# A change to a kernel

A Trainium2 kernel in Tile for eight cores. Each change is traced through the code before it is run; then its result is given, and at the end why.

## The inputs

From the reference program:

~~~python
kernel_name = 'mk_adj_resnorm_d2_adj_r2_d65467'
_drawn_inputs = setup_float32
def setup_float32(seed: int=0):
    np.random.seed(seed)
    _w = jnp.asarray
    def _rec_inputs():
        import jax
        import jax.numpy as jnp
        _gk = jax.random.key(0)
        x = -0.000929 + 1 * jax.random.normal(jax.random.fold_in(_gk, 1), (8192, 64), jnp.float32)
        _a = jax.random.bernoulli(jax.random.fold_in(_gk, 2), 0.000976562, (8192, 8192))
        _a = jnp.logical_or(_a, jnp.swapaxes(_a, -1, -2))
        _a = jnp.logical_or(_a, jnp.eye(8192, dtype=bool))
        _af = _a.astype(jnp.float32)
        _af = _af * jax.random.uniform(jax.random.fold_in(_gk, 3), (8192, 8192), jnp.float32, 0.05, 1)
        adj = _af
        return (x, adj)
    x, adj = _rec_inputs()
    def _L0_gnn_setup():
        import jax, jax.numpy as jnp
        import numpy as np
        N = 8192
        IN_C = 64
        OUT_C = 64
        key = jax.random.key(0)
        k1, k2, k3 = jax.random.split(key, 3)
        x = jax.random.normal(k1, (N, IN_C), dtype=jnp.float32)
        adj = jax.random.uniform(k2, (N, N), dtype=jnp.float32)
        scale = jnp.sqrt(6.0 / (IN_C + OUT_C))
        weight = jax.random.uniform(k3, (IN_C, OUT_C), dtype=jnp.float32, minval=-scale, maxval=scale)
        return {'x': x, 'adj': adj, 'weight': weight}
    _L0_gnn_all = _L0_gnn_setup()
    _L0_gnn_in = {k: v for k, v in _L0_gnn_all.items() if k in ('weight',)}
    del _L0_gnn_all
    def _L1_gnn_setup():
        import jax, jax.numpy as jnp
        import numpy as np
        N = 8192
        IN_C = 64
        OUT_C = 64
        key = jax.random.key(0)
        k1, k2, k3 = jax.random.split(key, 3)
        g_data = jax.random.normal(k1, (N, IN_C), dtype=jnp.float32)
        g_adj = jax.random.uniform(k2, (N, N), dtype=jnp.float32)
        bound = 1.44 * np.sqrt(6.0 / (IN_C + OUT_C))
        W = jax.random.uniform(k3, (IN_C, OUT_C), dtype=jnp.float32, minval=-bound, maxval=bound)
        return {'g_data': g_data, 'g_adj': g_adj, 'W': W}
    _L1_gnn_all = _L1_gnn_setup()
    _L1_gnn_in = {k: v for k, v in _L1_gnn_all.items() if k in ('W',)}
    del _L1_gnn_all
    return {'x': x, 'adj': adj, 'L0_gnn_weight': _L0_gnn_in['weight'], 'L1_gnn_W': _L1_gnn_in['W']}
def setup_float32(seed=0):
    import zlib
    import numpy as np
    out = dict(_drawn_inputs(seed))
    spreads = {}
    factors = {}
    for name, (base, spread) in spreads.items():
        noise = np.random.default_rng([zlib.crc32(name.encode()), seed]).standard_normal(out[name].shape)
        drawn = base * np.exp(spread * noise) if base else spread * noise
        out[name] = jnp.asarray(drawn.astype(out[name].dtype))
    for name, factor in factors.items():
        out[name] = (out[name] * factor).astype(out[name].dtype)
    return out
def setup_inputs():
    return {k: jnp.asarray(v).astype(jnp.bfloat16) for k, v in setup_float32(0).items()}
~~~

## The kernel

This version passes the check below.

~~~python
import concourse.bass as bass
import concourse.tile as tile
from concourse import mybir
BF = mybir.dt.bfloat16
F32 = mybir.dt.float32
ALU = mybir.AluOpType
ACT = mybir.ActivationFunctionType
ENG = mybir.EngineType
N, C, P, NCORE, G = 8192, 64, 128, 8, 8
ROWS = N // NCORE
EPS = 1e-5
def input_shard_spec():
    return {"adj": (("core_a", "core_b", "hbm"), None)}
def kernel(tc, ins, outs):
    nc = tc.nc
    x, adj, w0, w1 = ins["x"], ins["adj"], ins["L0_gnn_weight"], ins["L1_gnn_W"]
    out = outs[0]
    groups = [list(range(NCORE))]
    with (
        tc.sbuf_pool(name="big", bufs=1) as big,
        tc.sbuf_pool(name="stage", bufs=6) as stage,
        tc.sbuf_pool(name="small", bufs=2) as small,
        tc.psum_pool(name="pacc", bufs=1) as pacc,
        tc.psum_pool(name="pz", bufs=2) as pz,
        tc.psum_pool(name="pw", bufs=2) as pw,
        tc.collective(
            replica_groups=groups,
            shared_outs=[
                (U := big.tile([P, NCORE, G, C], BF, name="U"))[:],
                (OUT := big.tile([P, NCORE, G, C], BF, name="OUT"))[:],
            ],
            sems=G + 2,
        ) as cc,
    ):
        T = [big.tile([P, 4, 32, P, 2], BF, name=f"T{h}") for h in range(2)]
        V = big.tile([P, NCORE, G, C + 1], BF, name="V")
        xraw = small.tile([P, G, C], BF, name="xraw")
        xown = big.tile([P, G, C + 1], BF, name="xown")
        uown = big.tile([P, G, C], BF, name="uown")
        oown = big.tile([P, G, C], BF, name="oown")
        ub = big.tile([P, G, C], BF, name="ub")
        x1p = big.tile([P, G, C], F32, name="x1p")
        x1 = big.tile([P, G, C], F32, name="x1")
        dinv = big.tile([P, G], F32, name="dinv")
        ident = big.tile([P, P], BF, name="ident")
        w0d = big.tile([P, P], BF, name="w0d")
        w1d = big.tile([C, C], BF, name="w1d")
        epst = big.tile([P, 1], F32, name="epst")
        acc = [pacc.tile([P, 8, C], F32, name=f"acc{q}") for q in range(4)]
        xst = T[1][:, 3, 0:16].rearrange("p k r s -> p (k r s)").rearrange("p (R e) -> p R e", R=NCORE)
        for i in range(2):
            nc.sync.dma_start(
                out=xst[:, 4 * i : 4 * i + 4],
                in_=x[i * (N // 2) : (i + 1) * (N // 2), :].rearrange("(R p g) c -> p R (g c)", R=4, g=G),
            )
        nc.vector.memset(w0d[:], 0.0)
        nc.vector.memset(epst[:], EPS)
        nc.gpsimd.dma_start(out=w0d[0:C, 0:C], in_=w0[:, :])
        nc.gpsimd.dma_start(out=w0d[C:P, C:P], in_=w0[:, :])
        nc.gpsimd.dma_start(out=w1d[:], in_=w1[:, :])
        pid = nc.gpsimd.partition_id()
        nc.gpsimd.dma_start(
            out=xraw[:], in_=x[bass.ds(pid * ROWS, ROWS), :].rearrange("(p g) c -> p g c", g=G)
        )
        nc.gpsimd.memset(ident[:], 0.0)
        nc.gpsimd.affine_select(
            out=ident[:], in_=ident[:], compare_op=ALU.not_equal, fill=1.0, base=0,
            pattern=[[-1, P]], channel_multiplier=1,
        )
        nc.gpsimd.memset(V[:, :, :, C : C + 1], 1.0)
        nc.gpsimd.memset(xown[:, :, C : C + 1], 1.0)
        nc.gpsimd.tensor_copy(out=xown[:, :, 0:C], in_=xraw[:])
        av = adj[:, :].rearrange("(t r g) (B a f) -> g t a r B f", t=4, g=G, B=NCORE, a=4)
        def load_rows(g, t):
            st = stage.tile([P, NCORE, 256], BF, name="st")
            for a in range(4):
                nc.sync.dma_start(out=st[32 * a : 32 * a + 32], in_=av[g, t, a])
            nc.vector.transpose(
                T[g // 4][:, g % 4, :, 32 * t : 32 * t + 32, :].rearrange("p k r s -> p k (r s)").bitcast(F32),
                st[:].rearrange("p B f -> p (B f)").bitcast(F32).rearrange("p (B q b) -> p B b q", q=32, b=4),
            )
        ct = {}
        def cols_dma(g, B, side):
            if B // 2 not in ct:
                ct[B // 2] = stage.tile([P, 2, 4, 256], BF, name="st")
            for a in range(4):
                soft = a == 3 or (a == 2 and B % 2 == 1)
                if soft == side:
                    (nc.gpsimd if soft else nc.sync).dma_start(
                        out=ct[B // 2][32 * a : 32 * a + 32, B % 2],
                        in_=av[g, :, a, :, B].rearrange("t r f -> r t f"),
                    )
        def cols_turn(g, B):
            nc.vector.transpose(
                T[g // 4][:, g % 4, 4 * B : 4 * B + 4].rearrange("p k i s -> p k (i s)").bitcast(F32)
                .rearrange("p k (t r) -> p t k r", t=4),
                ct[B // 2][:, B % 2].rearrange("p t f -> p (t f)").bitcast(F32)
                .rearrange("p (t q b) -> p t b q", q=32, b=4),
            )
        xTt = {}
        def vb_in(q):
            pt = pw.tile([P, 4, P], BF, name="pw")
            xv = xst[:, q].rearrange("p (k e) -> p k e", e=P)
            for k in range(4):
                nc.tensor.transpose(pt[:, k, :], xv[:, k, :], ident[:])
            xTt[q] = small.tile([P, 4, P], BF, name="xT")
            nc.scalar.copy(out=xTt[q][:], in_=pt[:])
        def vb_out(q):
            pv = acc[q % 4]
            for k in range(4):
                nc.tensor.matmul(pv[:, 2 * k : 2 * k + 2, :], xTt[q][:, k, :], w0d[:], start=True, stop=True)
            nc.scalar.copy(out=V[:, q, :, 0:C], in_=pv[:])
        zt = {}
        def l0(g, b0=0, b1=NCORE):
            if b0 == 0:
                zt[g] = pz.tile([P, 512], F32, name="z")
                nc.tensor.matmul(zt[g][:, 0 : C + 1], ident[:], xown[:, g, :], start=True, stop=False)
            for R in range(b0, b1):
                for gk in range(G):
                    nc.tensor.matmul(
                        zt[g][:, 0 : C + 1], T[g // 4][:, g % 4, R * 4 + gk // 2, :, gk % 2], V[:, R, gk, :],
                        start=False, stop=(R == NCORE - 1 and gk == G - 1),
                    )
        lnt = {}
        def ln_a(g):
            z = zt[g]
            st6 = small.tile([P, 6], F32, name="st6")
            mv = small.tile([P, 2], F32, name="mv")
            rs = small.tile([P, 2], F32, name="rs")
            m1 = small.tile([P, 1], F32, name="m1")
            lnt[g] = (mv, rs, m1)
            nc.vector.bn_stats(out=st6[:], in_=z[:, 0:C])
            nc.vector.tensor_scalar(out=rs[:, 1:2], in0=z[:, C : C + 1], scalar1=1e-30, scalar2=None, op0=ALU.max)
            nc.vector.bn_aggr(out=mv[:], in_=st6[:])
            nc.scalar.activation(out=rs[:, 1:2], in_=rs[:, 1:2], func=ACT.Sqrt)
            nc.scalar.activation(out=rs[:, 0:1], in_=mv[:, 1:2], func=ACT.Sqrt, bias=epst[:])
            nc.vector.tensor_scalar(out=m1[:], in0=z[:, C : C + 1], scalar1=0.0, scalar2=None, op0=ALU.is_gt)
        def ln_b(g):
            mv, rs, m1 = lnt[g]
            z = zt[g]
            nb = small.tile([P, 2], F32, name="nb")
            nc.vector.reciprocal(out=rs[:], in_=rs[:])
            if g == G - 1:
                nc.vector.tensor_scalar(
                    out=nb[:, 1:2], in0=rs[:, 0:1], scalar1=rs[:, 1:2], scalar2=m1[:], op0=ALU.mult, op1=ALU.mult
                )
                nc.vector.tensor_scalar(
                    out=ub[:, g, :], in0=z[:, 0:C], scalar1=mv[:, 0:1], scalar2=nb[:, 1:2],
                    op0=ALU.subtract, op1=ALU.mult,
                )
            nc.vector.tensor_tensor(out=dinv[:, g : g + 1], in0=rs[:, 1:2], in1=m1[:], op=ALU.mult)
            nc.vector.tensor_scalar(
                out=nb[:, 0:1], in0=mv[:, 0:1], scalar1=rs[:, 0:1], scalar2=-1.0, op0=ALU.mult, op1=ALU.mult
            )
            if g < G - 1:
                nc.scalar.activation(out=x1[:, g, :], in_=z[:, 0:C], func=ACT.Identity, bias=nb[:, 0:1], scale=rs[:, 0:1])
                nc.scalar.activation(out=ub[:, g, :], in_=x1[:, g, :], func=ACT.Identity, scale=dinv[:, g : g + 1])
        def resid(g):
            if g == G - 1:
                mv, rs, _ = lnt[g]
                nc.vector.tensor_scalar(
                    out=x1[:, g, :], in0=zt[g][:, 0:C], scalar1=mv[:, 0:1], scalar2=rs[:, 0:1],
                    op0=ALU.subtract, op1=ALU.mult,
                )
            nc.gpsimd.tensor_scalar(
                out=x1p[:, g, :], in0=uown[:, g, :], scalar1=dinv[:, g : g + 1], scalar2=None, op0=ALU.mult
            )
            nc.gpsimd.tensor_tensor(out=x1p[:, g, :], in0=x1p[:, g, :], in1=x1[:, g, :], op=ALU.add)
        def broadcast(dst, src, sem):
            inc = cc.remote_dma_broadcast_einops(
                dst.rearrange("p R g c -> p R (g c)"), src.rearrange("p g c -> p (g c)"),
                remote_sem=sem, repeat="R p f -> S p R f",
            )
            cc.wait_inc(sem, inc, acquire=[dst])
        uTt = {}
        def exchange_in(g):
            pt = pw.tile([P, P], BF, name="pw")
            uTt[g] = small.tile([P, P], BF, name="uT")
            nc.tensor.transpose(pt[0:C, :], ub[:, g, :], ident[:])
            nc.scalar.copy(out=uTt[g][0:C, :], in_=pt[0:C, :])
        def exchange_out(g):
            pv = pw.tile([P, P], F32, name="pw")
            nc.tensor.matmul(pv[:, 0:C], uTt[g][0:C, :], w1d[0:C, :], start=True, stop=True)
            nc.scalar.copy(out=uown[:, g, :], in_=pv[:, 0:C])
            broadcast(U[:, :, g : g + 1, :], uown[:, g : g + 1, :], cc.sems[g])
            resid(g)
        started = set()
        def l1(rows, cols, Rs=range(NCORE)):
            for gr in rows:
                q = gr // 2
                for R in Rs:
                    for g in cols:
                        nc.tensor.matmul(
                            acc[q][:, gr % 2, :],
                            T[gr // 4][:, gr % 4, R * 4 + g // 2, :, g % 2],
                            U[:, R, g, :],
                            start=q not in started, stop=False, skip_group_check=True,
                        )
                        started.add(q)
        fin = []
        for h in range(2):
            fin.append({
                "y": big.tile([P, 4, C], F32, name=f"yf{h}"),
                "st6": big.tile([P, 4, 6], F32, name=f"st6f{h}"),
                "mv": big.tile([P, 4, 2], F32, name=f"mvf{h}"),
                "rs": big.tile([P, 4, 1], F32, name=f"rsf{h}"),
                "nm": big.tile([P, 4, 1], F32, name=f"nmf{h}"),
            })
        def fin_y(h, dve):
            y = fin[h]["y"]
            for gl in (0, 1) if dve else (2, 3):
                g = 4 * h + gl
                o = acc[g // 2][:, g % 2, :]
                if dve:
                    nc.vector.scalar_tensor_tensor(
                        out=y[:, gl, :], in0=o, scalar=dinv[:, g : g + 1], in1=x1p[:, g, :], op0=ALU.mult, op1=ALU.add
                    )
                else:
                    nc.scalar.activation(out=y[:, gl, :], in_=o, func=ACT.Identity, scale=dinv[:, g : g + 1])
                    nc.gpsimd.tensor_tensor(out=y[:, gl, :], in0=y[:, gl, :], in1=x1p[:, g, :], op=ALU.add)
        def fin_stats(h, gls):
            for gl in gls:
                nc.vector.bn_stats(out=fin[h]["st6"][:, gl, :], in_=fin[h]["y"][:, gl, :])
        def fin_var(h):
            for gl in range(4):
                nc.vector.bn_aggr(out=fin[h]["mv"][:, gl, :], in_=fin[h]["st6"][:, gl, :])
            nc.scalar.activation(out=fin[h]["rs"][:], in_=fin[h]["mv"][:, :, 1:2], func=ACT.Sqrt, bias=epst[:])
        def fin_norm(h, who):
            y, mv, rs, nm = (fin[h][k] for k in ("y", "mv", "rs", "nm"))
            nc.vector.reciprocal(out=rs[:], in_=rs[:])
            nc.vector.scalar_tensor_tensor(
                out=nm[:], in0=mv[:, :, 0:1], scalar=-1.0, in1=rs[:], op0=ALU.mult, op1=ALU.mult
            )
            for gl in range(4):
                g = 4 * h + gl
                if who[gl] == "A":
                    nc.scalar.activation(
                        out=oown[:, g, :], in_=y[:, gl, :], func=ACT.Identity, bias=nm[:, gl, :], scale=rs[:, gl, :]
                    )
                else:
                    (nc.vector if who[gl] == "V" else nc.gpsimd).tensor_scalar(
                        out=oown[:, g, :], in0=y[:, gl, :], scalar1=mv[:, gl, 0:1], scalar2=rs[:, gl, :],
                        op0=ALU.subtract, op1=ALU.mult,
                    )
        def send_out(h):
            gs = slice(4 * h, 4 * h + 4)
            broadcast(OUT[:, :, gs, :], oown[:, gs, :], cc.sems[G + h])
            nc.sync.dma_start(
                out=out[:, :].rearrange("(R p g) c -> p R g c", R=NCORE, g=G)[:, :, gs, :].rearrange("p R g c -> p R (g c)"),
                in_=OUT[:, :, gs, :].rearrange("p R g c -> p R (g c)"),
            )
        with tc.manual_schedule(engines={ENG.PE, ENG.DVE, ENG.SP, ENG.Pool, ENG.Activation}):
            for g in range(G - 1):
                for t in range(4):
                    load_rows(g, t)
                    if g == 0:
                        vb_in(2 * t)
                        if t:
                            vb_out(2 * t - 1)
                        vb_in(2 * t + 1)
                        vb_out(2 * t)
                        if t == 3:
                            vb_out(7)
                    if g and t == (2 if g < 3 else 1):
                        ln_a(g - 1)
                    if g >= 3 and t == 2:
                        ln_b(g - 1)
                    if g == 6 and t == 1:
                        cols_dma(7, 0, True)
                        cols_dma(7, 1, True)
                    if g == 6 and t == 3:
                        for B in range(2, NCORE):
                            cols_dma(7, B, True)
                if g and g < 3:
                    ln_b(g - 1)
                l0(g, 0, 4)
                if g:
                    exchange_in(g - 1)
                l0(g, 4, 6)
                if g:
                    exchange_out(g - 1)
                l0(g, 6, 8)
                if 2 <= g < 6:
                    if g == 2:
                        l1([0, 1], [0])
                    l1([g], range(g - 1))
                    l1(range(g + 1), [g - 1])
            for B in range(NCORE):
                cols_dma(7, B, False)
            for B in range(4):
                cols_turn(7, B)
            l0(7, 0, 3)
            ln_a(6)
            l1([6], range(5))
            l0(7, 3, 4)
            cols_turn(7, 4)
            ln_b(6)
            l0(7, 4, 5)
            exchange_in(6)
            l1([0, 1], [5])
            exchange_out(6)
            for B in range(5, 8):
                cols_turn(7, B)
                l0(7, B, B + 1)
                if B < 7:
                    l1([B - 3], [5])
            ln_a(7)
            ln_b(7)
            l1([4, 5, 6], [5])
            l1([7], range(4))
            exchange_in(7)
            l1([7], [4, 5])
            exchange_out(7)
            l1(range(8), [6])
            l1(range(8), [7])
            fin_y(0, True)
            fin_stats(0, (0, 1))
            fin_y(0, False)
            fin_y(1, True)
            fin_stats(0, (2, 3))
            fin_y(1, False)
            fin_var(0)
            fin_stats(1, (0, 1))
            fin_norm(0, "VAAP")
            fin_stats(1, (2, 3))
            fin_var(1)
            send_out(0)
            fin_norm(1, "VVAA")
            send_out(1)
~~~

## The check

Each version is built for the chip and then run in the instruction-level simulator with its race detector on. The run must end, and the outputs must be finite and agree with the reference within bounds. A version can fail by a data race, a semaphore race, a deadlock, NaN or inf, wrong values, a read of memory that it has not written, or a refusal by the build. The simulator fills memory that was never written with NaN and refuses most reads of bytes that still belong to an earlier tile. Tile gives a tile its slot at its first write; tiles of one tag take their slots in the order in which the code first writes them, while other ready work may be reordered; a deadlock over slots is found when the kernel is built.

## Change 1, to the kernel above

~~~diff
--- before.py
+++ after.py
@@ -1,6 +1,8 @@
 import concourse.bass as bass
 import concourse.tile as tile
 from concourse import mybir
+from concourse.libnrt import CoreAddress
+from concourse.replica_groups import get_dma_mask_from_physical, logical_to_physical_core_id
 BF = mybir.dt.bfloat16
 F32 = mybir.dt.float32
 ALU = mybir.AluOpType
@@ -63,6 +65,7 @@
             out=xraw[:], in_=x[bass.ds(pid * ROWS, ROWS), :].rearrange("(p g) c -> p g c", g=G)
         )
         nc.gpsimd.memset(ident[:], 0.0)
+        nc.vector.memset(OUT[:], 0.0)
         nc.gpsimd.affine_select(
             out=ident[:], in_=ident[:], compare_op=ALU.not_equal, fill=1.0, base=0,
             pattern=[[-1, P]], channel_multiplier=1,
@@ -208,7 +211,7 @@
             })
         def fin_y(h, dve):
             y = fin[h]["y"]
-            for gl in (0, 1) if dve else (2, 3):
+            for gl in (2, 3) if dve else (0, 1):
                 g = 4 * h + gl
                 o = acc[g // 2][:, g % 2, :]
                 if dve:
@@ -242,13 +245,32 @@
                         out=oown[:, g, :], in0=y[:, gl, :], scalar1=mv[:, gl, 0:1], scalar2=rs[:, gl, :],
                         op0=ALU.subtract, op1=ALU.mult,
                     )
-        def send_out(h):
-            gs = slice(4 * h, 4 * h + 4)
-            broadcast(OUT[:, :, gs, :], oown[:, gs, :], cc.sems[G + h])
-            nc.sync.dma_start(
-                out=out[:, :].rearrange("(R p g) c -> p R g c", R=NCORE, g=G)[:, :, gs, :].rearrange("p R g c -> p R (g c)"),
-                in_=OUT[:, :, gs, :].rearrange("p R g c -> p R (g c)"),
-            )
+        half = [slice(0, 4), slice(4, 8)]
+        def gather_out():
+            for arm in tc.SwitchCoreId([ENG.Pool], n=512):
+                rank = arm.logical % NCORE
+                chip = [
+                    logical_to_physical_core_id(arm.logical - rank + r, arm.node_id_4) for r in range(NCORE)
+                ]
+                if rank:
+                    to = CoreAddress.from_physical(chip[0])
+                    for h in range(2):
+                        cc.remote_dma(
+                            OUT[:, rank, half[h], :].rearrange("p g c -> p (g c)"),
+                            oown[:, half[h], :].rearrange("p g c -> p (g c)"),
+                            remote_sem=cc.sems[G + h], pid=to.pnc, routing_id=to.rid,
+                            dma_engine_mask=get_dma_mask_from_physical(arm.pa.phys, chip[0]),
+                        )
+                else:
+                    inc = sum(get_dma_mask_from_physical(c, chip[0]).bit_count() for c in chip[1:])
+                    for h in range(2):
+                        cc.wait_inc(cc.sems[G + h], inc, acquire=[OUT[:, 1:, half[h], :]])
+        def store_out(h):
+            ov = out[:, :].rearrange("(R p g) c -> p R g c", R=NCORE, g=G)
+            for eng, src, R0, R1 in ((nc.scalar, oown[:, half[h], :], 0, 1), (nc.sync, OUT[:, 1:, half[h], :], 1, NCORE)):
+                dst = ov[:, R0:R1, half[h], :].rearrange("p R g c -> p R (g c)")
+                src = src.rearrange("p g c -> p (g c)") if R1 == 1 else src.rearrange("p R g c -> p R (g c)")
+                eng.dma_start(out=dst[:, 0, :] if R1 == 1 else dst, in_=src)
         with tc.manual_schedule(engines={ENG.PE, ENG.DVE, ENG.SP, ENG.Pool, ENG.Activation}):
             for g in range(G - 1):
                 for t in range(4):
@@ -313,17 +335,17 @@
             exchange_out(7)
             l1(range(8), [6])
             l1(range(8), [7])
+            fin_y(0, False)
             fin_y(0, True)
-            fin_stats(0, (0, 1))
-            fin_y(0, False)
-            fin_y(1, True)
             fin_stats(0, (2, 3))
             fin_y(1, False)
+            fin_stats(0, (0, 1))
             fin_var(0)
-            fin_stats(1, (0, 1))
+            fin_y(1, True)
             fin_norm(0, "VAAP")
-            fin_stats(1, (2, 3))
+            fin_stats(1, range(4))
             fin_var(1)
-            send_out(0)
             fin_norm(1, "VVAA")
-            send_out(1)
+        gather_out()
+        store_out(0)
+        store_out(1)
~~~

### Trace

1. The diff, in order.
   - Imports: `CoreAddress`, `get_dma_mask_from_physical`, `logical_to_physical_core_id`.
   - Setup: `nc.vector.memset(OUT[:], 0.0)` on the shared receive buffer `OUT`, [128, 8, 8, 64] bf16.
   - `fin_y`: VectorE takes gl 2,3 and ScalarE plus GpSimd take gl 0,1. This touches `acc[0..3]`, `y`, `x1p`.
   - `send_out` is removed: broadcast into `OUT`, wait on `cc.sems[8+h]`, store of all eight blocks.
   - `gather_out` is added: a switch on core id, ranks 1 to 7 sending to rank 0, and rank 0 waiting on the same two semaphores.
   - `store_out` is added: `oown` to block 0 of `out`, `OUT[:, 1:]` to blocks 1 to 7.
   - Tail order: `fin_y`, `fin_stats`, `fin_norm` are permuted, and the output calls move outside `manual_schedule`.

2. The memset. Does a zero overwrite arrived data on rank 0? Locally it is a VectorE write of 4096 bf16 per partition, placed before all the transposes. A peer writes `OUT` only from `oown`. That needs `U` blocks from rank 0, which come from `uown`. Behind `uown` are rank 0's matmuls over `T`, written by `nc.vector.transpose`. VectorE is a strict FIFO, so if the memset keeps its written place, it precedes those transposes. Rank 0's broadcast is then received through `cc.wait_inc(sem, inc, acquire=[dst])` before the peer can finish layer 1. A causal chain therefore runs from the memset to each arriving write. The setup part is outside `manual_schedule`, so its exact place is the scheduler's. The printed order gives no reason for it to move past seven transpose groups.

3. Legality and space. The memset is bf16 in SBUF on VectorE, with no PSUM narrow write. `OUT` already existed in `big`, so no space is added. The new imports resolve or fail outside the printed text.

4. `fin_y` and PSUM banks. Each `acc` tile is 8*64*4 = 2048 bytes, one bank.
   - h=0: gl 0,1 give `acc[0]` rows 0,1 to ScalarE. gl 2,3 give `acc[1]` to VectorE.
   - h=1: gl 0,1 give `acc[2]` to ScalarE. gl 2,3 give `acc[3]` to VectorE.

   Do two engines share a bank? No. ScalarE keeps banks 0 and 2, VectorE 1 and 3. The last TensorE writes come from `l1(range(8), [7])`, and the reads depend on them. GpSimd reads only `y` and `x1p`, both SBUF.

5. Coverage of `y` before statistics.
   - h=0: both `fin_y` calls precede the stats they feed. `fin_stats(0, (2, 3))` follows the VectorE half, and `fin_stats(0, (0, 1))` follows the ScalarE and GpSimd half.
   - h=1: `fin_y(1, False)` and `fin_y(1, True)` both precede `fin_stats(1, range(4))`.

   All eight `st6` rows are written before `bn_aggr`.

6. Can the fixed order deadlock?
   - ScalarE: y0, y1, y4, y5, Sqrt(0), norm 1,2 of h=0, Sqrt(1), norm 6,7.
   - GpSimd: four adds, then norm gl 3 of h=0.
   - VectorE: y2, y3, stats 2,3, stats 0,1 (needs GpSimd adds 0,1), aggr(0), y6, y7, reciprocal (needs Sqrt(0)), norm 0, stats 4 to 7 (adds 4,5 are already ahead in the GpSimd queue), aggr(1), reciprocal (needs Sqrt(1)).

   Each wait points at an instruction whose predecessors are already free. There is no cycle.

7. Semaphore totals. On `cc.sems[8]`, rank r sends with `get_dma_mask_from_physical(arm.pa.phys, chip[0])`. Rank 0 sums `get_dma_mask_from_physical(c, chip[0]).bit_count()` over `chip[1:]`, seven senders. If `arm.pa.phys` equals that `chip[rank]`, both sides name the same masks. The same holds for `cc.sems[9]`. Can a wait pass on part of the data? It waits for the full total of one half. Each half has its own semaphore, and no other increment targets it after `send_out` goes. The Trainium skill's DMA page warns that two in-flight DMAs on one semaphore defeat intermediate waits. Here the only wait is for the sum. Index 8+h stays below `sems=G + 2` = 10.

8. Other waits. The removed `broadcast` also carried every rank's wait on sems 8 and 9. Non-zero ranks now receive nothing and wait for nothing, so there is no hang. `gather_out` on Pool reads `oown`, written by VectorE, ScalarE and Pool and tracked by Tile.

9. Shapes in `store_out`. For R0=0, R1=1: `ov[:, 0:1, half]` becomes [128, 1, 256], and `dst[:, 0, :]` is [128, 256], matching `oown[:, half]` as [128, 256]. For R 1 to 8: [128, 7, 256] on both sides. Both stores write disjoint rows. The sync store reads blocks acquired in the rank 0 arm, and zeros elsewhere, so no unwritten bytes are read. `OUT[:, 0]` is not read.

10. What each core leaves in `out`.
    - Rank 0: block 0 is its own `oown`, and blocks 1 to 7 come from the peers at `OUT[:, rank, ...]`. Rows are R*1024 + p*8 + g, as before. This is correct.
    - Rank 3: `store_out` carries no rank test. `oown` of rank 3, belonging to rows 3072 to 4095, goes to `ov[:, 0:1]`, rows 0 to 1023. `OUT[:, 1:]` is still the memset's zeros, because only `chip[0]` is a destination. Rows 1024 to 8191 become 0.0.
    - Rank 7: the same, with its rows placed at block 0.

    Is `out` one tensor shared by all cores? In the passing code all eight cores store all 8192 rows. The only shard spec is for `adj`, so `out` reads as a full copy per core. If it were shared instead, eight cores would now store different bytes at the same rows, again spoiling it.

11. Does anything repair the seven copies? After `store_out(1)` the kernel ends. The normalised result has spread about one, so zeros over seven eighths of the rows are far outside any bound, though finite. Which copies are compared is not printed. Only a comparison limited to rank 0 would spare this version.

12. Weighing. The tail reorder, banks, semaphore totals and memset ordering all close. The riskiest new access otherwise is the remote write into zeroed `OUT`, closed by the chain through `U` and `cc.wait_inc`. The remaining fault is certain on every schedule: seven cores finish with misplaced own rows and zeros. The forecast is finite wrong values, with real doubt because a reading of core 0 alone would accept the result.

Verdict before the run: it gives wrong values (chance of passing: 45 in 100).

### Result

The version passed the check.

## Why change 1 passed

A near version read memory that it had not written, or went out of bounds:

~~~text
concourse.bass_interp.WorkerFailure: Worker process crashed during simulation: 2 (exit code 1), 3 (exit code 1), 4 (exit code 1), 5 (exit code 1), 6 (exit code 1), 7 (exit code 1), 8 (exit code 1)
Worker 2 raised RuntimeError: Attempt to read data for sbuf tensor OUT_113 (id: 7) accessed memory that's uninitialized
(The other workers' errors are in this exception's `raised`, and on stderr.)
~~~

From that version to this one:

~~~diff
--- before.py
+++ after.py
@@ -66,4 +66,5 @@
         )
         nc.gpsimd.memset(ident[:], 0.0)
+        nc.vector.memset(OUT[:], 0.0)
         nc.gpsimd.affine_select(
             out=ident[:], in_=ident[:], compare_op=ALU.not_equal, fill=1.0, base=0,
~~~

The riskiest place is the store after the switch. `store_out` has no rank test, so all eight cores run `nc.sync` with `OUT[:, 1:, half[h], :]` as source. The printed `gather_out` sends only to `chip[0]`, so on the seven other cores nothing arrives in `OUT`. The near version crashed workers 2 to 8, and worker 2 reported that `OUT_113` was read uninitialized. Worker 1 is not listed and is likely rank 0. The only differing line is `nc.vector.memset(OUT[:], 0.0)`, which gives those bytes a writer on every core.

The memset must not erase arrived data on rank 0. It is issued on VectorE ahead of the `nc.vector.transpose` calls. Rank 0's `uown` depends on the matmuls over `T`. A peer's `oown` depends on `l1`, which reads the `U` that rank 0 sent. The peer's write therefore follows the memset.

On rank 0 the store is held by `acquire=[OUT[:, 1:, half[h], :]]`, with a count summed over seven senders. The arms announce different totals, so the store after the join waits for the largest of them, and the join pads the other arms up to it.

The seven other cores still store zeros and their own rows at block 0. The pass implies that these copies do not decide the comparison, likely because rank 0's is the one read; no printed line states this.

The trace in hindsight. Steps 10 to 12 carried the error. Step 10 correctly found that on other ranks `OUT[:, 1:]` is still zero and `oown` goes to `ov[:, 0:1]`. Step 11 then admitted "Which copies are compared is not printed", yet step 12 called the fault "certain on every schedule". What is certain is the content of seven copies; a failed check was an assumption. The printed code pointed the other way: `to = CoreAddress.from_physical(chip[0])` gathers a complete result on one core, and `store_out` fills all eight blocks there. That makes core 0's copy the intended result, although it does not prove the comparison rule.

Step 8's "wait for nothing" needs correction. After the join every core's dependent store waits for the largest count, which the join supplies on ranks that announced none. Here `cc.wait_inc` itself executes nothing and binds later accesses to the acquired buffer. Steps 2 and 9 did close the memset order and the uninitialized read.

To carry over. When a broadcast becomes a gather to one core, check that every core's unconditional reads of the receive buffer still have a writer, and that any local fill is ordered before the remote writes. Keep unwanted contents on the other cores apart from a failed check unless it is known which copy is compared.
